# A change to a kernel

A Trainium2 kernel in raw Bass. Each change is traced through the code before it is run; then its result is given, and at the end why.

## The inputs

From the reference program:

~~~python
kernel_name = 'mk_decoder_preln_d2_seqx_r4_db0a2b'
~~~

The reference program's inputs, by name, type and shape:

~~~text
x: float32 [16, 112, 256]
ctx_1024: float32 [16, 375, 256]
mask_Bx1xSxS2_if1: int32 [16, 1, 112, 375]
mask_Bx1xSxS2_bk0: bool [16, 1, 112, 375]
L0_attn_qkv_w: float32 [3072, 256]
L0_attn_z_w: float32 [1024, 256]
L0_attn_b_w: float32 [8, 256]
L0_attn_a_w: float32 [8, 256]
L0_attn_conv_w: float32 [3072, 1, 4]
L0_attn_dt_bias: float32 [8]
L0_attn_A_log: float32 [8]
L0_attn_norm_w: float32 [128]
L0_attn_out_w: float32 [256, 1024]
L0_xattn_Wv: float32 [256, 256]
L0_xattn_Wk: float32 [256, 256]
L0_xattn_Wq: float32 [256, 256]
L0_xattn_Wo: float32 [256, 256]
L0_xattn_bo: float32 [256]
L0_ffn_gate_w: float32 [8, 256]
L0_ffn_gate_b: float32 [8]
L0_ffn_expert_w: float32 [8, 256, 256]
L0_ffn_expert_b: float32 [8, 256]
L1_attn_Wq: float32 [256, 256]
L1_attn_Wk: float32 [256, 256]
L1_attn_Wv: float32 [256, 256]
L1_xattn_Wq: float32 [256, 256]
L1_xattn_bq: float32 [256]
L1_xattn_Wk: float32 [256, 256]
L1_xattn_bk: float32 [256]
L1_xattn_Wv: float32 [256, 256]
L1_xattn_bv: float32 [256]
L1_xattn_Wo: float32 [256, 256]
L1_xattn_bo: float32 [256]
L1_ffn_w1_w: float32 [1024, 256]
L1_ffn_w1_s: float32 [1024]
L1_ffn_w2_w: float32 [1024, 256]
L1_ffn_w2_s: float32 [1024]
L1_ffn_h1_w: float32 [1024, 1024]
L1_ffn_h1_s: float32 [1024]
L1_ffn_h2_w: float32 [1024, 1024]
L1_ffn_h2_s: float32 [1024]
L1_ffn_w3_w: float32 [256, 1024]
L1_ffn_w3_s: float32 [256]
~~~

## The kernel

This version passes the check below. Parts that the changes do not touch are left out, as marked.

~~~python
from contextlib import ExitStack
import numpy as np
import concourse.bass as bass
from concourse import mybir
F32 = mybir.dt.float32
BF16 = mybir.dt.bfloat16
I32 = mybir.dt.int32
U8 = mybir.dt.uint8
ACT = mybir.ActivationFunctionType
ALU = mybir.AluOpType
AXX = mybir.AxisListType.X
B, T, D = 16, 112, 256
# ... lines 13 to 48 left out
w12 silu h0 h12 combined mixed gelu y_ps y ffn_x
# ... lines 50 to 68 left out
    k.before = sb("before", [T, T])
# ... lines 70 to 115 left out
    k.ps = ctx.enter_context(nc.psum_tensor("ps", [128, 8, 512], F32))
# ... lines 117 to 419 left out
    ps = k.ps
# ... lines 421 to 428 left out
        earlier = a if a >= AHEAD else a - 1
# ... lines 430 to 629 left out
    ps = k.ps
# ... lines 631 to 741 left out
    ps = k.ps
# ... lines 743 to 1096 left out
    ps, w, n = k.ps, k.xw[l], l * B
# ... lines 1098 to 1222 left out
    ps, w, base = k.ps, k.xw[l], l * B
# ... lines 1224 to 1303 left out
    def mask_turn(n, chunks, at, bank=7):
# ... lines 1305 to 1418 left out
        before, b_q = quad_at(step - 1)
# ... lines 1420 to 1459 left out
    ps, base = k.ps, l * B
# ... lines 1461 to 1466 left out
    def mask_copy(n, chunks, at, bank=7):
# ... lines 1468 to 1509 left out
        before, b_q = quad_at(step - 1)
# ... lines 1511 to 1545 left out
    ps, base = k.ps, l * B
# ... lines 1547 to 1591 left out
        before, b_q = quad_at(step - 1)
# ... lines 1593 to 1675 left out
        before, b_q = quad_at(step - 1)
# ... lines 1677 to 1695 left out
    ps, xT = k.ps, k.moe_xT[g % 2]
# ... lines 1697 to 1722 left out
    ps, j, e, bank = k.ps, n // 4, 2 * (n % 4), n % 4
# ... lines 1724 to 1760 left out
    ps = k.ps
# ... lines 1762 to 1811 left out
    ps, j, e, bank = k.ps, n // 4, 2 * (n % 4), n % 4
# ... lines 1813 to 1841 left out
    ps, qk = k.ps, k.big_b
# ... lines 1843 to 1900 left out
    ps, qk = k.ps, k.big_b
# ... lines 1902 to 1933 left out
    ps, qk = k.ps, k.big_b
# ... lines 1935 to 1946 left out
        if g:
            dve.wait_ge(s["A_PT_ps"], g)
            dve.wait_ge(s["attn_x"], 2 * g)
        dve.tensor_tensor(k.soft[0:T, :, :], p3(ps[0:T, 0, 0:GT]),
                          k.causal_neg[:, :].unsqueeze(1).to_broadcast([T, G, T]), ALU.add).then_inc(s["A_soft"], 1)
        dve.wait_ge(s["A_soft"], nth(g, 5, 0))
        dve.tensor_reduce(mx, k.soft[0:T, :, :], AXX, ALU.max).then_inc(s["A_soft"], 1)
        dve.wait_ge(s["A_soft"], nth(g, 5, 1))
        dve.tensor_tensor(k.soft[0:T, :, :], k.soft[0:T, :, :], mx.unsqueeze(2).to_broadcast([T, G, T]),
                          ALU.subtract).then_inc(s["A_soft"], 1)
        dve.wait_ge(s["A_P"], g + 1)
        dve.tensor_reduce(tot, k.soft[0:T, :, :], AXX, ALU.add).then_inc(s["A_soft"], 1)
        dve.wait_ge(s["A_soft"], nth(g, 5, 3))
        dve.reciprocal(tot, tot).then_inc(s["A_soft"], 1)
        if g < NG - 2:
            ln_dve(dve, k, s, LN_ATTN + g + 2, (g + 2) * G)
        if g < NG - 1:
            keys(g + 1)
        if g == NG - 2:
            cross_head_dve(dve, k, s, 1, 0)
            cross_head_dve(dve, k, s, 1, 1)
        if g == NG - 1:
            mask_rows(dve, k, s, B)
        dve.wait_ge(s["A_PV"], g + 1)
        dve.wait_ge(s["A_soft"], nth(g, 5, 4))
        for j in range(G):
            xs = k.x[:, g * G + j, :]
            ins = dve.scalar_tensor_tensor(xs, ps[0:T, j // 2, (j % 2) * D:(j % 2 + 1) * D], tot[:, j:j + 1], xs,
                                           ALU.mult, ALU.add)
            if j % 2:
                ins.then_inc(s["attn_x"], 1)
def attention_pool(pool, k, s):
    for g in range(NG):
        ln_pool(pool, k, s, LN_ATTN + g)
    cross_norm_pool(pool, k, s, 1, 0)
BEGUN_FFN = 4
def ffn_sp(sp, k, s, a, out):
    sp.wait_ge(s["PV"], 2 * B * QUADS)
    for n in range(2):
        sp.dma_start(k.hw[n][:, :, :], a[f"h{n + 1}"]).then_inc(s[f"hidden_w{n}"], 16)
    for g in range(NG):
        for n in range(2):
            sp.wait_ge(s["ffn_x"], 2 * g + n + 1)
            sp.dma_start(out[g, 2 * n:2 * n + 2].rearrange("b t d -> t b d"),
                         k.x[:, g * G + 2 * n:g * G + 2 * n + 2, :]).then_inc(s["out_done"], 16)
def ffn_pe_gate(pe, k, s, g, m):
    if m >= 2:
        pe.wait_ge(s["h0"], nth(g, HT, m - 2))
    for n in range(2):
        if g and n == 1 and m < 2:
            pe.wait_ge(s["y"], 2 * g - 1 + m)
        for c in range(KD):
            ins = pe.matmul(k.ps[:, 2 + 2 * n + m % 2, 0:GT], k.w12[:, n, c, m * 128:(m + 1) * 128], k.xT[:, c, :],
                            start=(c == 0), stop=(c == KD - 1))
        ins.then_inc(s["w12"], 1)
def ffn_act_gate(act, k, s, g, m):
    act.wait_ge(s["w12"], nth(g, 2 * HT, 2 * m))
    if m >= 2:
        act.wait_ge(s["h0"], nth(g, HT, m - 2))
    act.activation(k.silu[:, m % 2, :], k.ps[:, 2 + m % 2, 0:GT], ACT.Silu, scale=k.hid_s[:, 0, m:m + 1]).then_inc(s["silu"], 1)
def ffn_dve_gate(dve, k, s, g, m):
    dve.wait_ge(s["silu"], nth(g, HT, m))
    dve.wait_ge(s["w12"], nth(g, 2 * HT, 2 * m + 1))
    dve.scalar_tensor_tensor(k.big_a[:, m, :], k.ps[:, 4 + m % 2, 0:GT], k.hid_s[:, 1, m:m + 1], k.silu[:, m % 2, :],
                             ALU.mult, ALU.mult).then_inc(s["h0"], 1)
FIRST_HALF, SECOND_HALF = slice(0, NT), slice(NT, GT)
PRODUCTS = ((1, 0), (1, 1), (2, 0), (2, 1), (6, 0), (5, 0), (7, 0), (3, 0), (4, 0), (6, 1), (5, 1), (7, 1), (3, 1), (4, 1),
            (1, 2), (6, 2), (5, 2), (7, 2), (2, 2), (3, 2), (4, 2), (1, 3), (6, 3), (5, 3), (7, 3), (2, 3), (3, 3), (4, 3))
COMBINED = (("C11", 0), ("C11", 1), ("U", 0), ("R", 0), ("C22", 0), ("W", 0), ("C12", 0), ("C21", 0),
            ("U", 1), ("R", 1), ("C22", 1), ("W", 1), ("C12", 1), ("C21", 1),
            ("U", 2), ("R", 2), ("C22", 2), ("W", 2), ("C11", 2), ("C12", 2), ("C21", 2),
            ("U", 3), ("R", 3), ("C22", 3), ("W", 3), ("C11", 3), ("C12", 3), ("C21", 3))
GELUS = (("P1", 0), ("P1", 1), ("C11", 0), ("C11", 1), ("C22", 0), ("C12", 0), ("C21", 0), ("C22", 1), ("C12", 1), ("C21", 1),
         ("P1", 2), ("C22", 2), ("C11", 2), ("C12", 2), ("C21", 2), ("P1", 3), ("C22", 3), ("C11", 3), ("C12", 3), ("C21", 3))
def product_done(q, p, m):
    return HT + len(PRODUCTS) * (q - 1) + PRODUCTS.index((p, m)) + 1
def combined_done(q, part, m):
    return len(COMBINED) * (q - 1) + COMBINED.index((part, m)) + 1
def gelu_done(q, part, m):
    return HT + len(GELUS) * (q - 1) + GELUS.index((part, m)) + 1
# ... lines 2027 to 2033 stand in the diff
def weight_sums(eng, k, s, n):
    w, ready = k.hw[n], s[f"hidden_w{n}"]
    left, right = slice(0, HID // 2), slice(HID // 2, HID)
    eng.wait_ge(ready, 16)
    for c in range(QT):
        eng.tensor_tensor(k.S3[n][c], w[:, c, left], w[:, c, right], ALU.subtract).then_inc(ready, 1)
    for c in range(QT):
        eng.wait_ge(ready, 16 + c + 1)
        eng.tensor_tensor(k.S2[n][c], w[:, QT + c, right], k.S3[n][c], ALU.subtract).then_inc(ready, 1)
    for c in range(QT):
        eng.wait_ge(ready, 16 + QT + c + 1)
        eng.tensor_tensor(k.S4[n][c], w[:, QT + c, left], k.S2[n][c], ALU.subtract).then_inc(ready, 1)
    if n == 0:
        eng.wait_ge(s["h12"], HT)
    for c in range(QT):
        eng.tensor_tensor(w[:, c, right], w[:, c, right], w[:, QT + c, right], ALU.add).then_inc(ready, 1)
ALL_SUMS = 16 + 4 * QT
def source_sums(dve, k, s, q, i):
    src = (k.big_a, k.big_b)[q % 2]
    at = 4 * QT * (q - 1) + 4 * i
    if q % 2 == 0:
        dve.wait_ge(s["h0"], nth(q // 2, HT, QT + i))
    elif q == 1:
        dve.wait_ge(s["gelu"], QT + i + 1)
    else:
        dve.wait_ge(s["gelu"], gelu_done(q - 1, "C21", i))
    if q > 1 and i == 0:
        dve.wait_ge(s["h12"], product_done(q - 1, 4, QT - 1))
    dve.tensor_tensor(k.T3[i], src[:, QT + i, SECOND_HALF], src[:, i, SECOND_HALF], ALU.subtract).then_inc(s["mixed"], 1)
    dve.wait_ge(s["mixed"], at + 1)
    dve.tensor_tensor(k.T2[i], k.T3[i], src[:, i, FIRST_HALF], ALU.add).then_inc(s["mixed"], 1)
    dve.tensor_tensor(src[:, i, SECOND_HALF], src[:, i, SECOND_HALF], src[:, i, FIRST_HALF], ALU.subtract).then_inc(s["mixed"], 1)
    dve.wait_ge(s["mixed"], at + 2)
    dve.tensor_tensor(k.T4[i], src[:, QT + i, FIRST_HALF], k.T2[i], ALU.subtract).then_inc(s["mixed"], 1)
def ffn_pe(pe, k, s):
    ps = k.ps
    def hidden(m, cs):
        for c in cs:
            ins = pe.matmul(ps[:, m % 4, 0:GT], k.hw[0][:, c, m * 128:(m + 1) * 128], k.big_a[:, c, :],
                            start=(c == 0), stop=(c == HT - 1))
        return ins
    def whole_layer():
        pe.wait_ge(s["hidden_w0"], 16)
        pe.wait_ge(s["h0"], HT - 1)
        for m in range(2):
            hidden(m, range(HT - 1))
        pe.wait_ge(s["h0"], HT)
        for m in range(2):
            hidden(m, (HT - 1,)).then_inc(s["h12"], 1)
        for m in range(2, HT):
            if m >= 4:
                pe.wait_ge(s["gelu"], m - 3)
            hidden(m, range(HT)).then_inc(s["h12"], 1)
    def product(q, p, m):
        n = q % 2
        src, w = (k.big_a, k.big_b)[n], k.hw[n]
        at, far = slice(m * 128, (m + 1) * 128), slice((QT + m) * 128, (QT + m + 1) * 128)
        for c in range(QT):
            lhsT, rhs = {1: (w[:, c, at], src[:, c, FIRST_HALF]), 2: (w[:, QT + c, at], src[:, QT + c, FIRST_HALF]),
                         3: (k.S4[n][c][:, at], src[:, QT + c, SECOND_HALF]), 4: (w[:, QT + c, far], k.T4[c]),
                         5: (w[:, c, far], src[:, c, SECOND_HALF]), 6: (k.S2[n][c][:, at], k.T2[c]),
                         7: (k.S3[n][c][:, at], k.T3[c])}[p]
            ins = pe.matmul(ps[:, product_bank(p, m), FIRST_HALF], lhsT, rhs, start=(c == 0), stop=(c == QT - 1))
        ins.then_inc(s["h12"], 1)
# ... lines 2098 to 2104 stand in the diff
            summed(q, "R", m - 1)
        else:
            pe.wait_ge(s["gelu"], gelu_done(q, "P1", 1))
        product(q, 5, m)
        if m:
            summed(q, "W", m - 1)
        product(q, 7, m)
    def tile_end(q, m):
        if m:
            summed(q, "C12", m - 1)
# ... lines 2115 to 2121 stand in the diff
        if n == 0:
            pe.wait_ge(s["h0"], HT * (g + 1) - 1)
        elif q == 1:
            pe.wait_ge(s["gelu"], HT - 1)
        else:
            pe.wait_ge(s["gelu"], gelu_done(q - 1, "C11", QT - 1))
        product(q, 1, 0)
        product(q, 1, 1)
        if n and g < NG - 1:
            if g == 0:
                pe.wait_ge(s["c_x"], 2 * B)
            ln_pe(pe, k, s, LN_FFN + g + 1, 6)
        if n == 0:
            pe.wait_ge(s["h0"], HT * (g + 1))
        elif q == 1:
            pe.wait_ge(s["gelu"], HT)
        else:
            pe.wait_ge(s["gelu"], gelu_done(q - 1, "C21", QT - 1))
        product(q, 2, 0)
        product(q, 2, 1)
        pe.wait_ge(s[f"hidden_w{n}"], ALL_SUMS)
        pe.wait_ge(s["mixed"], 4 * QT * q)
        for m in (0, 1):
# ... lines 2145 to 2151 stand in the diff
            product(q, 2, m)
            tile_end(q, m)
    def result(j, cs):
        for c in cs:
            ins = pe.matmul(ps[0:T, 4 + j // 2, (j % 2) * D:(j % 2 + 1) * D], k.big_a[:, c, j * T:(j + 1) * T],
                            k.w3[:, c, :], start=(c == 0), stop=(c == HT - 1))
        return ins
    ready = [c for c in range(HT) if c % QT < QT - 1]
    for g in range(NG):
        if g:
            pe.wait_ge(s["lnT_dve"], LN_FFN + KD * g + KD)
        for m in range(0 if g else BEGUN_FFN, HT):
            ffn_pe_gate(pe, k, s, g, m)
        q = 2 * g + 1
        if g:
            layer_by_halves(2 * g)
        else:
            whole_layer()
        pe.wait_ge(s["hidden_w1"], 16)
        layer_by_halves(q)
        pe.wait_ge(s["gelu"], gelu_done(q, "C11", QT - 1))
        result(0, ready)
        pe.wait_ge(s["combined"], combined_done(q, "C12", QT - 1))
        result(2, ready)
        pe.wait_ge(s["gelu"], gelu_done(q, "C21", QT - 1))
        for j in (0, 2):
            result(j, (QT - 1, HT - 1))
        for j in (1, 3):
            result(j, range(HT)).then_inc(s["y_ps"], 1)
def ffn_act(act, k, s):
    ps = k.ps
    def gelu(dst, m, source, columns, scale):
        act.activation(dst[:, m, columns], source, ACT.Gelu, scale=scale[:, m:m + 1]).then_inc(s["gelu"], 1)
    def layer_by_halves(q):
        n = q % 2
        dst, scale = (k.big_b, k.big_a)[n], k.hid_s[:, 2 + n, :]
        def copy(m):
            act.wait_ge(s["h12"], product_done(q, 1, m))
            act.activation(first_product(k, q, m), ps[:, product_bank(1, m), FIRST_HALF], ACT.Copy).then_inc(s["gelu"], 1)
        def part(name, m):
            act.wait_ge(s["combined"], combined_done(q, name, m))
            tile = m + (QT if name in ("C21", "C22") else 0)
            at = FIRST_HALF if name in ("C11", "C21") else SECOND_HALF
            gelu(dst, tile, dst[:, tile, at], at, scale)
        copy(0)
        copy(1)
        part("C11", 0)
        part("C11", 1)
        for m in (0, 1):
            part("C22", m)
            part("C12", m)
            part("C21", m)
        for m in (2, 3):
            copy(m)
            part("C22", m)
            part("C11", m)
            part("C12", m)
            part("C21", m)
    for g in range(NG):
        for m in range(0 if g else 2, HT):
            ffn_act_gate(act, k, s, g, m)
        if g:
            layer_by_halves(2 * g)
        else:
            for m in range(HT):
                act.wait_ge(s["h12"], m + 1)
                gelu(k.big_b, m, ps[:, m % 4, 0:GT], slice(0, GT), k.hid_s[:, 2, :])
        layer_by_halves(2 * g + 1)
def ffn_dve(dve, k, s):
    ps = k.ps
    def transposed(g):
        for c in range(KD):
            ln_copy(dve, k, s, LN_FFN + g, c, 6 + c, k.xT[:, c, :], "lnT_dve")
    def parts_of(q, m):
        dst = (k.big_b, k.big_a)[q % 2]
        return dst[:, m, FIRST_HALF], dst[:, m, SECOND_HALF], dst[:, QT + m, FIRST_HALF], dst[:, QT + m, SECOND_HALF]
    def c11_of(q, m):
        c11, c12, c21, c22 = parts_of(q, m)
        dve.wait_ge(s["gelu"], gelu_done(q, "P1", m))
        dve.wait_ge(s["h12"], product_done(q, 2, m))
        if m >= 2:
            dve.wait_ge(s["combined"], combined_done(q, "U", m))
        dve.tensor_tensor(c11, first_product(k, q, m), ps[:, product_bank(2, m), FIRST_HALF], ALU.add).then_inc(s["combined"], 1)
    def combine(q, m):
        c11, c12, c21, c22 = parts_of(q, m)
        p6, p5, p7, p3, p4 = (ps[:, product_bank(p, m), FIRST_HALF] for p in (6, 5, 7, 3, 4))
        if m >= 2:
            dve.wait_ge(s["gelu"], gelu_done(q, "P1", m))
        dve.wait_ge(s["h12"], product_done(q, 6, m))
        dve.tensor_tensor(c21, first_product(k, q, m), p6, ALU.add).then_inc(s["combined"], 1)
        dve.wait_ge(s["combined"], combined_done(q, "U", m))
# ... lines 2243 to 2442 left out
~~~

## The check

Each version is built for the chip and then run in the instruction-level simulator with its race detector on. The run must end, and the outputs must be finite and agree with the reference within bounds. A version can fail by a data race, a semaphore race, a deadlock, NaN or inf, wrong values, a read of memory that it has not written, or a refusal by the build. The simulator fills memory that was never written with NaN and refuses most reads of bytes that still belong to an earlier tile.

## Change 1, to the kernel above

~~~diff
--- before.py
+++ after.py
@@ -2027,7 +2027,7 @@
 def product_bank(p, m):
     if p <= 2 and m == 1:
         return (2, 5)[p - 1]
-    return {1: 0, 6: 1, 5: 2, 7: 3, 2: 4, 3: 5, 4: 1}[p]
+    return {1: 0, 6: 1, 5: 2, 7: 3, 2: 4, 3: 5, 4: 1 if m else 0}[p]
 def first_product(k, q, m):
     dst = (k.big_b, k.big_a)[q % 2]
     return dst[:, QT + m, SECOND_HALF] if m < 2 else dst[:, m, FIRST_HALF]
@@ -2098,7 +2098,7 @@
     def summed(q, part, m):
         pe.wait_ge(s["combined"], combined_done(q, part, m))
     def tile_after_first(q, m):
-        if m:
+        if m >= 2:
             summed(q, "C21", m - 1)
         product(q, 6, m)
         if m:
@@ -2115,7 +2115,8 @@
         else:
             summed(q, "C11", 1)
         product(q, 3, m)
-        summed(q, "U", m)
+        if m:
+            summed(q, "U", m)
         product(q, 4, m)
     def layer_by_halves(q):
         g, n = q // 2, q % 2
@@ -2145,7 +2146,10 @@
             tile_after_first(q, m)
             tile_end(q, m)
         for m in (2, 3):
-            pe.wait_ge(s["gelu"], gelu_done(q, "P1", m - 2 if m == 2 else 2))
+            if m == 2:
+                summed(q, "C21", 0)
+            else:
+                pe.wait_ge(s["gelu"], gelu_done(q, "P1", 2))
             product(q, 1, m)
             tile_after_first(q, m)
             summed(q, "C11", m - 2 if m == 2 else 2)
~~~

### Trace

1. The diff, hunk by hunk.
 - `product_bank`: product 4 of tile 0 moves from PSUM bank 1 to bank 0. For m >= 1 it stays in bank 1.
 - `tile_after_first`: the wait on `combined` for ("C21", m-1) before `product(q, 6, m)` now runs only for m >= 2, so m = 1 loses it.
 - `tile_end`: the wait on ("U", m) before `product(q, 4, m)` is dropped for m = 0.
 - `for m in (2, 3)`: at m = 2 the `gelu` wait for ("P1", 0) becomes a `combined` wait for ("C21", 0). m = 3 keeps ("P1", 2).

2. Bank map after the change.
 - Tile 0: p1 in 0, p2 in 4, p6 in 1, p5 in 2, p7 in 3, p3 in 5, p4 in 0.
 - Tile 1: p1 in 2, p2 in 5, p6 in 1, p5 in 2, p7 in 3, p3 in 5, p4 in 1.
 - Only the bank changes. The output still covers `FIRST_HALF` columns of one bank, with a legal matmul destination.

3. Is bank 0 free when product (4, 0) writes it? It held product (1, 0), read by the ACT `copy(0)`. In `tile_after_first` with m = 0 the PE takes the `else` branch: `pe.wait_ge(s["gelu"], gelu_done(q, "P1", 1))`. That count is HT + 20(q-1) + 2, and `copy(1)` follows `copy(0)` on ACT's strict FIFO queue, so bank 0 has been read. This wait comes before product (5, 0), well before product (4, 0). The new destination is closed.

4. Does tile 0 still need U before product (4, 0)? Formerly product 4 overwrote p6 in bank 1. Now it writes bank 0, so that particular overwrite is gone and the removed wait is not needed for product (4, 0) itself.

5. Who next writes bank 1? Product (6, 1) does, in the second trip of `for m in (0, 1)`. Its reader to outlast is the DVE instruction in `combine(q, 0)`: `dve.tensor_tensor(c21, first_product(k, q, m), p6, ALU.add).then_inc(s["combined"], 1)`. By `COMBINED`, that is ("U", 0), index 2, so the count is 28(q-1) + 3.

6. PE waits between product (6, 0) and product (6, 1), for q = 1:
 - after (6, 0): `gelu` for ("P1", 1); then products 5 and 7;
 - `tile_end(q, 0)`: `summed(q, "C11", 1)`, which is `combined` >= 2; then product 3;
 - no U wait; then product 4;
 - m = 1: the C21 wait is skipped since 1 < 2; `product(q, 6, 1)` is issued.
 The highest `combined` value demanded is 2, while the read of bank 1 signals 3. The `gelu` count demanded is only the second copy, which ACT performs without any dependence on U. `summed(q, "R", 0)`, count 4, would cover U, but it stands after product (6, 1).

7. Can another edge order them? DVE waits for `product_done(q, 6, 0)` before reading, which orders the read after the old write only. The waits on `hidden_w` and `mixed` come before tile 0. Product (6, 1) has no internal wait. So the DVE read of bank 1 and the PE write of bank 1, same partitions and same columns, are unordered. Before the change either removed wait closed this: U, count 3, or C21 of tile 0, a later count. The Trainium skill's PSUM page makes a TensorE write beside a VectorE access in one bank and quadrant a collision, and asks for a semaphore guard by bank.

8. Does timing save it? After count 2, DVE has only the U add left, while PE runs products 3 and 4. They may well finish later in time, yet no semaphore states it, and a race detector judges by order.

9. Remaining places. Product (1, 2) writes bank 0, now read last as p4 of tile 0. The m = 2 wait is on ("C21", 0); the name matches the final sum of tile 0, though the rest of `combine` is left out. Since ("C21", 0) is count 8, it also implies that `first_product` of tile 0 was ready, so `copy(0)` is covered. Product (4, 1) in bank 1 keeps its ("U", 1) wait, and product (6, 2) keeps ("C21", 1). Banks 2, 3 and 5 keep their waits.

10. No wait was added that depends on later PE work: ("C21", 0) needs only tile 0 products, already issued, so no deadlock appears. The one fault is the unordered reuse of bank 1 by product (6, 1) against the U read of tile 0, met at q = 1 and repeated in every layer by halves. Wrong values would need the write to overlap or overtake the read. The forecast is a data race on PSUM bank 1.

Verdict before the run: it fails with a data race (chance of passing: 4 in 100).

### Result

The version failed with a data race.

~~~text
PsumBankConflict: PSUM bank conflict (core 0): PE WRITE(ps) and the earlier DVE READ(ps) both use PSUM bank 1, partitions 0-31, and nothing orders them: the earlier instruction is DVE instruction #2937 and engine PE is only synchronized with DVE instructions through #2936.
Prior Instruction I-22690 : DVE TensorTensor wait:S[s_h12]>=13 out=[dt.float32@big_a_set+1792:[[3584, 128], [1, 224]]] in=[dt.float32@big_a_set+2016:[[3584, 128], [1, 224]], dt.float32@ps_set+512:[[4096, 128], [1, 224]]] op=AluOpType.add  update:S[s_combined]++1
Current Instruction I-11422 :  PE Matmult out=[dt.float32@ps_set+512:[[4096, 128], [1, 224]]] in=[dt.float32@kq_w_set+512:[[1024, 128], [1, 224]], dt.float32@expert_w_set+128:[[4096, 128], [1, 128]]] start_tensor_calc=True stop_tensor_calc=False tile_size=(128, 128) tile_position=(0, 0) 
~~~

## Trying a fix

Step 6 found this fault. The message's bank 1 read waiting for `s_h12` >= 13 is tile 0's U add at q = 1, DVE #2937; PE knows only #2936, the count 2. Product (6, 1) needs U of tile 0, count 3, not the later C21.

~~~diff
--- before.py
+++ after.py
@@ -2099,6 +2099,6 @@
         pe.wait_ge(s["combined"], combined_done(q, part, m))
     def tile_after_first(q, m):
-        if m >= 2:
-            summed(q, "C21", m - 1)
+        if m:
+            summed(q, "C21" if m >= 2 else "U", m - 1)
         product(q, 6, m)
         if m:
~~~

The U wait orders the tile 0 read of bank 1 before product (6, 1); U needs only product (6, 0), already issued, so no cycle arises. Product 4 keeps bank 0 and the shorter waits. The risk is that the R, W and C12 waits at m = 1, formerly covered by C21, now carry banks 2, 3 and 5 alone. Their names and order suggest they follow the last readers, so a pass is likely. Chance of passing: 92 in 100.

The patched version passed the check.

The pass confirms that a U wait before product (6, 1) orders the bank 1 reuse in the simulator; the patched version was not run on a chip. It cures the fault and still lets product (4, 0) go ahead of U. The forecast's "U needs only product (6, 0)" is false: the add also reads `first_product`, and DVE's earlier C11 adds wait for copies and product 2. Products (1, 0), (1, 1), (2, 0) and (2, 1) are all issued before product (6, 0), so there is still no cycle. Its reading of the R, W and C12 waits was a guess at left-out lines.

## Why change 1 failed

The deciding rule is from the Trainium skill's PSUM page: a TensorE write and a VectorE read in one bank and quadrant must be kept apart by a semaphore. Before the change ("U", 0) before product 4 and ("C21", 0) before product 6 both did so. A chip is exposed too: if the two overlap it raises `PSUM_COLLISION` with wrong reads, and if the write comes first the add takes the wrong product. How often they would meet is not run.

The trace in hindsight. Steps 5 to 7 decided it, and they hold. Step 8, "may well finish later in time", is a guess about timing and nothing rests on it. Steps 9 and 10 lean on the left-out part of `combine` for where p4 is last read and for what ("C21", 0) needs. Step 10's "needs only tile 0 products" is false: count 8 comes after ("C11", 1), count 2, which needs products (1, 1) and (2, 1) of tile 1. Both are issued before tile 0's product 6, so its conclusion of no deadlock stands. The pass of the patched version supports the wait for the p4 read and the absence of a deadlock in the simulator, since it keeps bank 0 for product (4, 0), leaves out the U wait before it, and keeps the ("C21", 0) wait at m = 2.

To carry over. When a product moves to another PSUM bank and its wait is dropped, check which later write to the old bank that wait also protected, and compare the semaphore count of the last read with the highest count the writer has demanded by then.
